# A change to a kernel

A Trainium2 kernel in raw Bass. Each change is traced through the code before it is run; then its result is given, and at the end why.

## The inputs

From the reference program:

~~~python
kernel_name = 'mk_seq_postln_d1_jaxref_r8_ed64c2'
~~~

The reference program's inputs, by name, type and shape:

~~~text
L0_attn_hidden_states: float32 [16, 256, 128]
L0_attn_w_q: float32 [1024, 128]
L0_attn_w_k: float32 [256, 128]
L0_attn_w_v: float32 [256, 128]
L0_attn_w_o: float32 [128, 1024]
L0_attn_w_kgen: float32 [3, 128]
L0_attn_b_kgen: float32 [3]
L0_attn_w_conv: float32 [128, 1, 3]
L0_attn_b_conv: float32 [128]
L0_ffn_wqkv: float32 [2, 128, 1536]
L0_ffn_q_scale: float32 [2, 64]
L0_ffn_k_scale: float32 [2, 64]
L0_ffn_wo: float32 [2, 512, 128]
L0_ffn_ln_g: float32 [2, 128]
L0_ffn_ln_b: float32 [2, 128]
L0_ffn_w1: float32 [2, 128, 682]
L0_ffn_b1: float32 [2, 682]
L0_ffn_w2: float32 [2, 341, 128]
L0_ffn_b2: float32 [2, 128]
~~~

## The kernel

This version passes the check below. Parts that the changes do not touch are left out, as marked.

~~~python
import concourse.bass as bass
from concourse import mybir
from contextlib import ExitStack
import math
import numpy as np
FP32 = mybir.dt.float32
BF16 = mybir.dt.bfloat16
ALU = mybir.AluOpType
ACT = mybir.ActivationFunctionType
AX = mybir.AxisListType
BATCH, SEQ, DIM = 16, 256, 128
P = 128
TILES = SEQ // P
A_HEADS, A_KV, A_HD = 16, 4, 64
# ... lines 15 to 18 left out
LAYERS, F_HEADS, F_HD, WINDOW = 2, 8, 64, 64
INNER = F_HEADS * F_HD
F_HID = int(DIM * 4 * 2 / 3)
LN_EPS = 1e-5
PAIR = 2
TURNS = BATCH // PAIR
A_SLOTS = PAIR * TILES
A_STEPS = A_SLOTS * A_KV
E_RING = 8
EXP_LAG, SUM_LAG, NORM_LAG, PV_LAG, OUT_LAG, LN_LAG = 1, 2, 5, 7, 11, 14
F_GROUPS = 2
F_GH = F_HEADS // F_GROUPS
# ... lines 31 to 41 stand in the diff
F_RING = 4
F_CHUNKS = -(-F_HID // P)
F_ROWS = [min(P, F_HID - P * c) for c in range(F_CHUNKS)]
QK_SCALE = 8.0
MASKED = -1e30
def wait(engine, sem, value):
    if isinstance(value, int) and value <= 0:
        return
    engine.wait_ge(sem, value)
class SharedBanks:
    BEFORE = {"drain2": "drain", "drain": "last", "last": "middle", "middle": "middle", "second": "first", "first": "pre"}
    def __init__(self, order, pre, stride, late):
        assert len(order) % 2 == 0
        self.order, self.pre, self.stride, self.late = order, pre, stride, late
    def bank(self, kind, local, turn):
        if turn == "pre":
            return (self.pre.index((kind, local)) + len(self.pre)) % 2
        return self.order.index((kind, local)) % 2
    def left_out(self, turn, kind, local):
        if kind in self.late:
# ... lines 62 to 64 left out
        return turn in ("drain", "drain2") or turn == "last" and local // (self.stride[kind] // PAIR) >= PAIR
    def before(self, kind, local, turn):
# ... lines 67 to 69 left out
        back, shift, at = self.order.index((kind, local)) - 2, 0, turn
        while True:
            if back < 0:
                at, shift, back = self.BEFORE[at], shift - 1, back + len(self.order)
# ... lines 74 to 76 left out
            if not self.left_out(at, *self.order[back]):
                return (*self.order[back], shift)
            back -= 2
def stage_a_banks():
    order = []
    for s in range(A_STEPS):
        slot, g = divmod(s, A_KV)
        p, tile = divmod(slot, TILES)
# ... lines 85 to 88 left out
        if tile == 1:
            order += [(k, per * (p + 1) + m) for k, per, m in A_PROJECTIONS[g]]
        order.append(("o", s - PV_LAG))
        if g == OUT_LAG % A_KV:
            order.append(("out", (s - OUT_LAG) // A_KV))
    pre = [("xT", 0), ("gate", 0)] + [(k, m) for g in range(A_KV) for k, per, m in A_PROJECTIONS[g]]
    stride = {"xT": PAIR, "gate": PAIR, "k": 2 * PAIR, "q": 4 * PAIR, "v": PAIR, "o": A_STEPS, "out": A_SLOTS}
    return SharedBanks(order, pre, stride, ("o", "out"))
# ... lines 97 to 105 stand in the diff
    for s in range(F_STEPS):
        p, at = divmod(s, F_BATCH)
        for fill in F_FILLS[at]:
            if isinstance(fill, str):
                lag, every = F_LATE[fill]
                order.append((fill, (s - lag) // every))
            else:
                kind, per, m, ahead = fill
# ... lines 114 to 120 stand in the diff
def build(nc, t):
    ctx = ExitStack()
    with ctx:
        def sb(name, shape, dt=FP32):
            return ctx.enter_context(nc.sbuf_tensor(name, shape, dt))
        def sem(name):
            return ctx.enter_context(nc.semaphore(name))
        banks = [ctx.enter_context(nc.psum_tensor(f"bank{i}", [P, 512], FP32)) for i in range(8)]
        x_in = t["x"].rearrange("b (t p) d -> p b t d", p=P)
        x1, x2, x3, x4, x_out = (t[k].rearrange("b (t p) d -> p b t d", p=P) for k in ("x1", "x2", "x3", "x4", "out"))
        ident = sb("ident", [P, P])
# ... lines 132 to 137 left out
        wo = sb("wo", [P, A_HEADS // 2, DIM])
# ... lines 139 to 150 left out
        hT = sb("hT", [P, SEQ])
# ... lines 152 to 161 left out
        oT = [sb(f"oT{r}", [P, A_HEADS // 2, P]) for r in range(2)]
# ... lines 163 to 168 left out
        wof = [sb(f"wof{l}", [P, INNER // P, DIM]) for l in range(LAYERS)]
        w1 = [sb(f"w1_{l}", [P, 2 * F_HID]) for l in range(LAYERS)]
        w2 = [sb(f"w2_{l}", [P, F_CHUNKS, DIM]) for l in range(LAYERS)]
        b1 = [sb(f"b1_{l}", [P, 2, F_CHUNKS]) for l in range(LAYERS)]
        b2 = [sb(f"b2_{l}", [P, DIM]) for l in range(LAYERS)]
        ln_g = [sb(f"ln_g{l}", [P, 1]) for l in range(LAYERS)]
        ln_b = [sb(f"ln_b{l}", [P, 1]) for l in range(LAYERS)]
        rotary = sb("rotary", [P, TILES, 4, F_HD])
        qk_scale = [sb(f"qk_scale{l}", [P, 4, F_HD]) for l in range(LAYERS)]
        table = [sb(f"table{l}", [P, TILES, 4, F_HD]) for l in range(LAYERS)]
        mask32 = sb("mask32", [P, 2 * (P + F_KEYS)])
        mask = sb("mask", [P, 2 * (P + F_KEYS)], BF16)
        ident16 = sb("ident16", [P, P], BF16)
        hn = [sb(f"hn{p}", [P, TILES, DIM]) for p in range(PAIR)]
        fhT = sb("fhT", [P, SEQ])
        sq = [sb(f"sq{r}", [P, INNER]) for r in range(2)]
        on_self = [sb(f"on_self{r}", [P, F_HEADS, F_HD]) for r in range(2)]
        on_partner = [sb(f"on_partner{r}", [P, F_HEADS, F_HD]) for r in range(2)]
        qk = [sb(f"qk{m}", [P, F_HEADS, F_HD]) for m in range(4)]
# ... lines 188 to 201 stand in the diff
        uT = [sb(f"uT{p}", [P, F_CHUNKS, SEQ]) for p in range(PAIR)]
        mn = [sb(f"mn{p}", [P, TILES, DIM]) for p in range(PAIR)]
        res = [sb(f"res{p}", [P, TILES, DIM]) for p in range(PAIR)]
        m_res = [sb(f"m_res{p}", [P, TILES, DIM]) for p in range(PAIR)]
        res1 = [sb(f"res1_{p}", [P, TILES, DIM]) for p in range(PAIR)]
        resb = [sb(f"resb{p}", [P, 2, TILES, DIM]) for p in range(PAIR)]
        yo = [sb(f"yo{p}", [P, TILES, DIM]) for p in range(PAIR)]
        zo = [sb(f"zo{p}", [P, TILES, DIM]) for p in range(PAIR)]
# ... lines 210 to 215 left out
        gate_weights_in, a_weights_in, weights_in = sem("gate_weights_in"), sem("a_weights_in"), sem("weights_in")
        ident_step, consts_set, pool_const = sem("ident_step"), sem("consts_set"), sem("pool_const")
        xn_in = [sem(f"xn{p}_in") for p in range(PAIR)]
        xr_in = [sem(f"xr{p}_in") for p in range(PAIR)]
        xo_out = [sem(f"xo{r}_out") for r in range(2)]
        made = {k: sem(f"{k}_made") for k in A_BANKS.stride}
        read = {k: sem(f"{k}_read") for k in A_BANKS.stride}
        wk_ctx_set, gate_exp, gate_step, conv_step, hT_set = (
            sem(n) for n in ("wk_ctx_set", "gate_exp", "gate_step", "conv_step", "hT_set"))
        scored, max_set, sub_done, exp_done, sum_done, coef_step, normed = (
            sem(n) for n in ("scored", "max_set", "sub_done", "exp_done", "sum_done", "coef_step", "normed"))
        wT_made, wT_read, pv_done = sem("wT_made"), sem("wT_read"), sem("pv_done")
        stats_waited, y_step, eps_added, rstd_set, xo_set = sem("stats_waited"), sem("y_step"), sem("eps_added"), sem("rstd_set"), sem("xo_set")
        f_made = {k: sem(f"f_{k}_made") for k in F_BANKS.stride}
        f_read = {k: sem(f"f_{k}_read") for k in F_BANKS.stride if k not in ("gates", "mix", "values")}
        gelu_done, u_done = sem("gelu_done"), sem("u_done")
        f_read.update(gates=gelu_done, mix=u_done, values=u_done)
        READ_COUNTS = {"gates": (F_CHUNKS, 2), "mix": (F_CHUNKS, 1), "values": (F_CHUNKS, F_CHUNKS)}
        f_o_made, f_o_read = sem("f_o_made"), sem("f_o_read")
        hn_in = [sem(f"hn{p}_in") for p in range(PAIR)]
        res_in = [sem(f"res{p}_in") for p in range(PAIR)]
        mn_in = [sem(f"mn{p}_in") for p in range(PAIR)]
        m_res_in = [sem(f"m_res{p}_in") for p in range(PAIR)]
        res1_in = [sem(f"res1_{p}_in") for p in range(PAIR)]
        f_out = [sem(f"f_out{r}") for r in range(2)]
        m_out = [sem(f"m_out{p}") for p in range(PAIR)]
# ... lines 242 to 256 stand in the diff
                pre()
            body(0, "first")
            with engine.Fori(1, TURNS - 1) as i:
                body(i, "middle")
            body(TURNS - 1, "last")
            body(TURNS, "drain")
        def f_steps(turn):
            for s in range(F_STEPS):
                slot, g = divmod(s, F_GROUPS)
                yield (s, slot, *divmod(slot, TILES), g)
        def f_fills(turn, s):
            p, at = divmod(s, F_BATCH)
            for fill in F_FILLS[at]:
# ... lines 270 to 273 left out
                elif prepares(turn, p, fill[3]):
# ... lines 275 to 281 left out
        def f_exists(turn, s, lag=0):
            if turn in ("first", "second"):
                return F_STEPS * (turn == "second") + s >= lag
            return turn not in ("drain", "drain2") or F_STEPS * (turn == "drain2") + s < lag
        def over_turns(engine, layer, body, pre=None):
# ... lines 287 to 296 left out
        def keys(tile):
            return (P, 0) if tile == 0 else (F_KEYS, P - WINDOW)
# ... lines 299 to 303 left out
        def exists(turn, s, lag=0):
            return not (turn == "first" and s < lag) and not (turn == "drain" and s >= lag)
        def prepares(turn, p, ahead=1):
# ... lines 307 to 331 left out
        def _(sp):
            def load(dst, b, done, x_in=x_in):
                sp.dma_start(dst[:, :, :], x_in[:, bass.ds(b, 1), :, :]).then_inc(done, 16)
            def pre():
# ... lines 336 to 339 left out
                ):
                    sp.dma_start(dst, src).then_inc(gate_weights_in, 16)
# ... lines 342 to 346 left out
                ):
                    sp.dma_start(dst, src).then_inc(a_weights_in, 16)
# ... lines 349 to 354 left out
                ):
                    sp.dma_start(dst, src).then_inc(weights_in, 16)
# ... lines 357 to 378 left out
            def load_shifted(dst, b, done, src):
                x = src[:, bass.ds(b, 1), :, :]
                sp.dma_start(dst[:, :, 0:HALF], x[:, :, :, 0:HALF]).then_inc(done, 16)
                sp.dma_start(dst[1:P, 0, HALF:DIM], x[0:P - 1, :, 0, HALF:DIM]).then_inc(done, 16)
                sp.dma_start(dst[0:1, 1, HALF:DIM], x[P - 1:P, :, 0, HALF:DIM]).then_inc(done, 16)
                sp.dma_start(dst[1:P, 1, HALF:DIM], x[0:P - 1, :, 1, HALF:DIM]).then_inc(done, 16)
            def layer_program(layer):
                src, mid, dst = (x1, x2, x3) if layer == 0 else (x3, x4, x_out)
# ... lines 387 to 390 left out
                def body(i, it, turn):
                    for p in range(PAIR):
                        b, bb = PAIR * i + p, PAIR * it + p
                        if prepares(turn, p, 2):
                            wait(sp, f_made["hT"], bb + 1)
                            load_shifted(hn[p], b + 2, hn_in[p], src)
                        if f_exists(turn, F_BATCH * p, 2 * F_BATCH):
                            for tile in range(TILES):
                                at = TILES * (p - 2) + tile
                                wait(sp, f_read["out"], F_SLOTS * it + at + 1)
                                sp.dma_start(mid[:, bass.ds(b - 2, 1), tile, :], xo[tile][:, :]).then_inc(f_out[tile], 16)
                        if prepares(turn, p, 0):
                            wait(sp, f_read["out"], TILES * (bb - 1))
# ... lines 404 to 408 left out
                        if f_exists(turn, F_BATCH * p, 4 * F_BATCH):
                            if last_layer:
                                wait(sp, z_set, b - 3)
                            else:
                                wait(sp, f_read["down"], bb - 3)
                            sp.dma_start(dst[:, bass.ds(b - 4, 1), :, :], (zo if last_layer else yo)[p][:, :, :]).then_inc(m_out[p], 16)
                        if f_exists(turn, F_BATCH * p, 2 * F_BATCH):
                            wait(sp, f_read["down"], bb - 3)
# ... lines 417 to 424 left out
        @block.gpsimd
        def _(pool):
            pool.memset(ones[:, :], 1.0).then_inc(consts_set, 1)
            pool.memset(halves[:, :], -0.5).then_inc(consts_set, 1)
            pool.memset(eps[:, :], LN_EPS).then_inc(consts_set, 1)
            pool.memset(xT[:, 0:1], 0.0).then_inc(consts_set, 1)
            pool.memset(xT[:, SEQ + 1:SEQ + 2], 0.0).then_inc(consts_set, 1)
# ... lines 432 to 438 stand in the diff
            for l in range(LAYERS):
                for tile in range(TILES):
                    nc.gpsimd.tensor_tensor(out=table[l][:, tile, :, :], in0=rotary[:, tile, :, :], in1=qk_scale[l][:, :, :],
                                            op=ALU.mult).then_inc(tables_set, 1)
            def body(i, turn):
                for s, slot, p, tile, g in steps(i, turn):
                    if exists(turn, s, NORM_LAG):
                        at, ng = divmod(s - NORM_LAG, A_KV)
# ... lines 447 to 449 left out
                        nc.gpsimd.tensor_tensor(
                            out=e[:, :, :, :], in0=e[:, :, :, :],
                            in1=coef[r][:, 2, A_REP * ng:A_REP * (ng + 1), :].unsqueeze(3).broadcast_to([P, A_REP, CHUNKS, CHUNK]),
                            op=ALU.mult).then_inc(normed, 1)
                    if g == (OUT_LAG + 1) % A_KV and exists(turn, s, OUT_LAG + 1):
# ... lines 455 to 458 left out
                        nc.gpsimd.tensor_tensor(out=rstd[r][:, 0:1], in0=mv[r][:, 1:2], in1=eps[:, 0:1], op=ALU.add).then_inc(eps_added, 1)
# ... lines 460 to 464 left out
            def layer_program(layer):
                last_layer = layer == LAYERS - 1
                def sums(it, local, m):
                    index = F_BANKS.stride["qk"] * it + local
                    pool.wait_ge(f_read["qk"], index + 1)
                    wait(pool, f_made["qkT"], index - 3)
                    nc.gpsimd.tensor_tensor(out=qk[m][:, :, :], in0=on_self[m % 2][:, :, :], in1=on_partner[m % 2][:, :, :],
                                            op=ALU.add).then_inc(added, 1)
# ... lines 473 to 479 left out
                def normalise(bb, m):
                    wait(pool, added, 4 * bb + m + 1)
                    nc.gpsimd.tensor_tensor(
                        out=qk[m][:, :, :], in0=qk[m][:, :, :],
                        in1=rnorm[:, F_HEADS * m:F_HEADS * (m + 1)].unsqueeze(2).broadcast_to([P, F_HEADS, F_HD]),
                        op=ALU.mult).then_inc(qk_normed, 1)
# ... lines 486 to 494 left out
                def rstd_of(mv2, out, step, done, stats, count):
                    pool.wait_ge(stats, TILES * (count + 1))
                    nc.gpsimd.tensor_tensor(out=out[:, 0, :], in0=mv2[:, :, 1], in1=eps[:, 0:TILES], op=ALU.add).then_inc(step, 1)
                    pool.wait_ge(step, count + 1)
                    nc.gpsimd.tensor_tensor(out=out[:, 1, :], in0=out[:, 0, :], in1=halves[:, 0:TILES], op=ALU.pow).then_inc(done, 1)
                def residual(i, it, local):
                    p, b, bb, turn_of = local % PAIR, PAIR * i + local, PAIR * it + local, local // PAIR
                    pool.wait_ge(m_res_in[p], 16 * (it + turn_of + 1))
                    wait(pool, f_read["down"], bb - 1)
                    nc.gpsimd.tensor_tensor(out=resb[p][:, 0, :, :], in0=m_res[p][:, :, :],
                                            in1=b2[layer][:, :].unsqueeze(1).broadcast_to([P, TILES, DIM]),
                                            op=ALU.add).then_inc(resb_step, 1)
                    if last_layer:
                        pool.wait_ge(res1_in[p], 16 * (i + turn_of + 1))
                        wait(pool, resb_step, BATCH * layer + 2 * b + 1)
                        nc.gpsimd.tensor_tensor(out=resb[p][:, 1, :, :], in0=resb[p][:, 0, :, :], in1=res1[p][:, :, :],
# ... lines 511 to 516 stand in the diff
                        if local is not None:
                            residual(i, it, local)
                        local = f_late(turn, s, "stats")
                        if local is not None:
                            rstd_of(mmv[local % PAIR], mrstd[local % PAIR], m_eps, m_rstd, m_stats, PAIR * it + local)
                        local = f_late(turn, s, "down")
                        if local is not None and last_layer:
                            rstd_of(zmv[local % PAIR], zrstd[local % PAIR], z_eps, z_rstd, z_stats, PAIR * i + local)
# ... lines 525 to 528 left out
        def _(act):
            def x_transposed(i, local, turn, b):
# ... lines 531 to 533 left out
                nc.scalar.activation(xT[:, 1:SEQ + 1], banks[6 + A_BANKS.bank("xT", local, turn)][:, 0:SEQ], ACT.Copy,
# ... lines 535 to 538 left out
            def projected(kind, i, local, turn, m, pb):
# ... lines 540 to 542 left out
                if kind == "q":
                    nc.scalar.activation(qT[pb][:, 2 * m:2 * m + 2, :], bank[:, :], ACT.Copy, scale=A_HD ** -0.5).then_inc(read[kind], 1)
                elif kind == "k":
                    nc.scalar.activation(kT[pb][:, 2 * m:2 * m + 2, :], bank[:, :], ACT.Copy).then_inc(read[kind], 1)
                else:
                    nc.scalar.activation(v[pb][:, :, :], bank[:, :], ACT.Copy).then_inc(read[kind], 1)
            def pre():
                act.wait_ge(consts_set, N_CONSTS)
# ... lines 551 to 554 left out
            def body(i, turn):
                for s, slot, p, tile, g in steps(i, turn):
                    if exists(turn, s, PV_LAG):
                        n = A_STEPS * i + s - PV_LAG
                        for hp in range(2):
                            act.wait_ge(wT_made, 2 * n + hp + 1)
                            wait(act, pv_done, 2 * (n - 1) + hp + 1)
                            nc.scalar.activation(wT[hp][:, :, :, :], banks[4 + hp][:, :], ACT.Copy).then_inc(wT_read, 1)
# ... lines 563 to 575 left out
                    if exists(turn, s, PV_LAG):
                        n = A_STEPS * i + s - PV_LAG
                        at, og = divmod(s - PV_LAG, A_KV)
                        act.wait_ge(pv_done, 2 * n + 2)
                        wait(act, made["out"], A_SLOTS * i + at - 1)
                        nc.scalar.activation(oT[at % 2][:, 2 * og:2 * og + 2, :],
                                             banks[6 + A_BANKS.bank("o", s - PV_LAG, "middle")][:, 0:2 * P], ACT.Copy).then_inc(read["o"], 1)
            stage_a(act, body, pre)
            def layer_program(layer):
                def prepare(it, kind, local, m, batch, turn):
                    act.wait_ge(f_made[kind], F_BANKS.stride[kind] * it + local + 1)
                    bank = banks[6 + F_BANKS.bank(kind, local, turn)]
                    par = (local // (F_BANKS.stride[kind] // PAIR)) % PAIR
                    if kind == "hT":
                        nc.scalar.activation(fhT[:, :], bank[:, 0:SEQ], ACT.Copy).then_inc(f_read[kind], 1)
                    elif kind == "qk":
                        wait(act, norm_step, 4 * batch + m - 1)
# ... lines 593 to 599 stand in the diff
                        nc.scalar.activation(qkT[par][:, 4 * half:4 * half + 4, P * tile:P * (tile + 1)],
                                             bank[:, :].rearrange("p (m q) -> p m q", m=4), ACT.Copy).then_inc(f_read[kind], 1)
                def pre():
                    if layer == 0:
                        act.wait_ge(f_consts, N_F_CONSTS)
                    for kind, local in F_BANKS.pre:
                        per = F_BANKS.stride[kind] // PAIR
                        prepare(TURNS * layer, kind, local, local % per, PAIR * TURNS * layer + local // per, "pre")
                def body(i, it, turn):
                    for s, slot, p, tile, g in f_steps(turn):
                        n = F_STEPS * it + s
                        if f_exists(turn, s, F_PV_LAG):
                            act.wait_ge(eT_made, n - F_PV_LAG + 1)
                            wait(act, f_o_made, n - F_PV_LAG)
                            nc.scalar.activation(eT[:, :, :], banks[4][:, :], ACT.Copy).then_inc(eT_read, 1)
                            if (s - F_PV_LAG) // F_GROUPS % TILES == 1:
                                nc.scalar.activation(eT_back[WINDOW:P, :, :], banks[5][0:WINDOW, :], ACT.Copy).then_inc(back_read, 1)
                        if f_exists(turn, s, F_EXP_LAG):
                            n_keys, _ = keys((s - F_EXP_LAG) // F_GROUPS % TILES)
# ... lines 619 to 632 stand in the diff
                                    name, col = ("gates", SEQ * c) if c < F_CHUNKS - 1 else ("mix", SEQ)
                                    act.wait_ge(f_made[name], bb + 1)
                                    nc.scalar.activation(ge[c][0:rows, :], banks[6 + F_BANKS.bank(name, local, "middle")][0:rows, col:col + SEQ],
                                                         ACT.Gelu, bias=b1[layer][0:rows, 1, c:c + 1]).then_inc(gelu_done, 1)
                            elif kind in ("hT", "qk", "v", "qkT"):
                                prepare(it, kind, local, m, PAIR * it + p + ahead, turn)
                over_turns(act, layer, body, pre)
            for layer in range(LAYERS):
                layer_program(layer)
        @block.vector
        def _(dve):
            def gate_weights(b):
                dve.wait_ge(read["xT"], b + 1)
                wait(dve, made["gate"], b)
                nc.vector.tensor_scalar(wk_ctx[:, :], wkgen[:, :], ctx_sum[:, 0:1], None, ALU.mult).then_inc(wk_ctx_set, 1)
            def gate_logit(b, local, turn):
# ... lines 649 to 651 left out
                nc.vector.scalar_tensor_tensor(gate[:, 0, :], banks[6 + A_BANKS.bank("gate", local, turn)][:, 0:KS], 1.0 / SEQ,
                                               bkgen[:, :], ALU.mult, ALU.add).then_inc(read["gate"], 1)
            def convolution(b):
                nc.vector.tensor_scalar(conv[:, 0, :], xT[:, 1:SEQ + 1], wconv[:, 1:2], bconv[:, 0:1],
                                        ALU.mult, ALU.add).then_inc(conv_step, 1)
                dve.wait_ge(conv_step, 3 * b + 1)
                nc.vector.scalar_tensor_tensor(conv[:, 1, :], xT[:, 0:SEQ], wconv[:, 0:1], conv[:, 0, :],
                                               ALU.mult, ALU.add).then_inc(conv_step, 1)
                dve.wait_ge(conv_step, 3 * b + 2)
                nc.vector.scalar_tensor_tensor(conv[:, 2, :], xT[:, 2:SEQ + 2], wconv[:, 2:3], conv[:, 1, :],
                                               ALU.mult, ALU.add).then_inc(conv_step, 1)
            def gated(b):
# ... lines 664 to 666 left out
                nc.vector.reciprocal(gate[:, 3, :], gate[:, 2, :]).then_inc(gate_step, 1)
                dve.wait_ge(gate_step, GATE_STEPS * b + 2)
                nc.vector.tensor_reduce(gate_sum[:, :], gate[:, 3, :], AX.X, ALU.add).then_inc(gate_step, 1)
# ... lines 670 to 672 left out
                nc.vector.tensor_scalar(hT[:, :], conv[:, 2, :], gate_sum[:, 0:1], 1.0 / KS,
                                        ALU.mult, ALU.mult).then_inc(hT_set, 1)
            def pre():
                dve.wait_ge(gate_weights_in, 16 * N_GATE_WEIGHTS)
                dve.wait_ge(consts_set, N_CONSTS)
# ... lines 678 to 698 left out
            def summed(i, turn, s):
                if exists(turn, s, SUM_LAG):
# ... lines 701 to 703 left out
                    nc.vector.tensor_reduce(sums[at % 2][:, A_REP * gg:A_REP * (gg + 1), :], E[(s - SUM_LAG) % E_RING][:, :, :, :],
                                            AX.X, ALU.add).then_inc(sum_done, 1)
                    if gg == A_KV - 1:
                        factors(A_SLOTS * i + at, at % 2)
            def body(i, turn):
                for s, slot, p, tile, g in steps(i, turn):
# ... lines 710 to 739 left out
                    if g == OUT_LAG % A_KV and exists(turn, s, OUT_LAG):
# ... lines 741 to 744 left out
                        nc.vector.tensor_tensor(y[r][:, :], banks[6 + A_BANKS.bank("out", at, "middle")][:, 0:DIM],
                                                xr[(at // TILES) % 2][:, at % TILES, :], ALU.add).then_inc(read["out"], 1)
# ... lines 747 to 751 left out
                    if g == LN_LAG % A_KV and exists(turn, s, LN_LAG):
# ... lines 753 to 756 left out
                        nc.vector.tensor_scalar(xo[r][:, :], y[r][:, :], mv[r][:, 0:1], rstd[r][:, 1:2],
                                                ALU.subtract, ALU.mult).then_inc(xo_set, 1)
            stage_a(dve, body, pre)
            dve.wait_ge(tables_set, LAYERS * TILES)
            nc.vector.tensor_copy(mask[:, :], mask32[:, :]).then_inc(f_consts, 1)
            nc.vector.tensor_copy(ident16[:, :], ident[:, :]).then_inc(f_consts, 1)
            def layer_program(layer):
                last_layer = layer == LAYERS - 1
                HALF = F_HD // 2
                def rotate(it, local, m, turn):
# ... lines 767 to 775 left out
                    nc.vector.tensor_tensor(on_partner[m % 2][:, :, HALF:F_HD], bank[:, :, 0:HALF], tab(1, HALF, F_HD),
                                            ALU.mult).then_inc(f_read["qk"], 1)
                    nc.vector.tensor_reduce(norm2[:, 0, F_HEADS * m:F_HEADS * (m + 1)],
                                            sq[m % 2][:, :].rearrange("p (h d) -> p h d", h=F_HEADS), AX.X, ALU.add).then_inc(norm_step, 1)
# ... lines 780 to 803 left out
                def mlp_fill(kind, i, it, local):
                    par, b, bb, turn_of = local % PAIR, PAIR * i + local, PAIR * it + local, local // PAIR
                    bank = banks[6 + F_BANKS.bank(kind, local, "middle")]
                    dve.wait_ge(f_made[kind], bb + 1)
                    if kind == "mT":
                        nc.vector.tensor_scalar(hT2[par][:, :], bank[:, 0:SEQ], ln_g[layer][:, 0:1], ln_b[layer][:, 0:1],
                                                ALU.mult, ALU.add).then_inc(f_read["mT"], 1)
# ... lines 811 to 815 left out
                    if kind == "down":
                        dve.wait_ge(resb_step, BATCH * layer + 2 * b + 2 if last_layer else bb + 1)
                        if not last_layer:
                            wait(dve, m_out[par], 16 * (it + turn_of))
                        nc.vector.tensor_tensor(yo[par][:, :, :], bank[:, 0:TILES * DIM].rearrange("p (t d) -> p t d", t=TILES),
                                                resb[par][:, 1 if last_layer else 0, :, :], ALU.add).then_inc(f_read["down"], 1)
                        if last_layer:
                            dve.wait_ge(f_read["down"], bb + 1)
                            stats(yo[par], zstat[par], zmv[par], z_bn, z_stats, b)
# ... lines 825 to 827 left out
                def body(i, it, turn):
                    for s, slot, p, tile, g in f_steps(turn):
                        n = F_STEPS * it + s
                        if f_exists(turn, s):
                            n_keys, _ = keys(tile)
                            e, m = fE[s % F_RING], fmx[s % 2]
                            both = [banks[2 * (s % 2) + k][:, 0:2 * n_keys].rearrange("p (a k) -> p a k", a=2) for k in range(2)]
                            dve.wait_ge(f_scored, n + 1)
                            for k in range(2):
                                nc.vector.tensor_reduce(m[:, k, :], both[k], AX.X, ALU.max).then_inc(f_max, 1)
                            wait(dve, eT_made, n - F_RING + 1)
                            for k in range(2):
                                dve.wait_ge(f_max, 2 * n + k + 1)
# ... lines 841 to 856 stand in the diff
                            if kind == "out":
                                at = local
                                j, r = F_SLOTS * it + at, at % 2
                                dve.wait_ge(f_made["out"], j + 1)
                                dve.wait_ge(res_in[(at // TILES) % PAIR], 16 * (it + at // TILES // PAIR + 1))
                                wait(dve, f_out[r], 16 * (2 * it + at // 2))
                                nc.vector.tensor_tensor(xo[r][:, :], banks[6 + F_BANKS.bank("out", at, "middle")][:, 0:DIM],
                                                        res[(at // TILES) % PAIR][:, at % TILES, :], ALU.add).then_inc(f_read["out"], 1)
                            if kind in ("mT", "mix", "values", "down"):
                                mlp_fill(kind, i, it, local)
                        local = f_late(turn, s, "stats")
                        if local is not None:
                            par = local % PAIR
                            dve.wait_ge(mn_in[par], 64 * (it + local // PAIR + 1))
                            stats(mn[par], mstat[par], mmv[par], m_bn, m_stats, PAIR * it + local)
# ... lines 872 to 875 left out
                        if local is not None and last_layer:
                            par = local % PAIR
                            dve.wait_ge(z_rstd, PAIR * i + local + 1)
                            wait(dve, m_out[par], 16 * (it + local // PAIR))
# ... lines 880 to 887 left out
        def _(pe):
# ... lines 889 to 900 left out
            def project(kind, i, local, turn, m, b):
# ... lines 902 to 904 left out
                for k in range(2):
                    dst = bank[:, 256 * k:256 * (k + 1)]
# ... lines 907 to 913 left out
            def pre():
                pe.wait_ge(gate_weights_in, 16 * N_GATE_WEIGHTS)
                pe.wait_ge(consts_set, N_CONSTS)
# ... lines 917 to 921 left out
            def body(i, turn):
                for s, slot, p, tile, g in steps(i, turn):
                    late = exists(turn, s, PV_LAG)
# ... lines 925 to 958 left out
                    if late:
                        n = A_STEPS * i + s - PV_LAG
                        at, og = divmod(s - PV_LAG, A_KV)
# ... lines 962 to 985 left out
            def layer_program(layer):
                free = lambda kind, local, it, turn: bank_free(pe, F_BANKS, f_read, kind, local, it, turn)
                def prepare(it, kind, local, m, batch, turn):
                    par = (local // (F_BANKS.stride[kind] // PAIR)) % PAIR
                    bank = banks[6 + F_BANKS.bank(kind, local, turn)]
                    free(kind, local, it, turn)
                    if kind == "hT":
                        pe.wait_ge(hn_in[par], 64 * (it + local // PAIR + 1))
                        for tt in range(TILES):
                            ins = nc.tensor.transpose(bank[:, P * tt:P * (tt + 1)], hn[par][:, tt, :], ident[:, :])
                    elif kind in ("qk", "v"):
                        tile, k = divmod(m, 2) if kind == "qk" else (m, 2)
                        pe.wait_ge(f_read["hT"], batch + 1)
                        ins = nc.tensor.matmul(bank[:, :], fhT[:, P * tile:P * (tile + 1)], wqkv[layer][:, INNER * k:INNER * (k + 1)],
                                               start=True, stop=True)
                    else:
                        pe.wait_ge(qk_normed, F_BANKS.stride[kind] * it + local + 1)
                        flat = qk[m][:, :, :].rearrange("p h d -> p (h d)")
# ... lines 1004 to 1006 left out
                    ins.then_inc(f_made[kind], 1)
                def mlp_fill(kind, it, local):
                    par, bb = local % PAIR, PAIR * it + local
# ... lines 1010 to 1017 left out
                    if kind == "gates":
                        pe.wait_ge(f_read["mT"], bb + 1)
# ... lines 1020 to 1027 left out
                    if kind == "down":
                        pe.wait_ge(u_done, F_CHUNKS * (bb + 1))
                        for tile in range(TILES):
                            for c, rows in enumerate(F_ROWS):
                                ins = nc.tensor.matmul(bank[:, DIM * tile:DIM * (tile + 1)],
                                                       uT[par][0:rows, c, P * tile:P * (tile + 1)], w2[layer][0:rows, c, :],
                                                       start=(c == 0), stop=(c == F_CHUNKS - 1))
                    ins.then_inc(f_made[kind], 1)
                def pre():
                    if layer == 0:
                        pe.wait_ge(weights_in, 16 * N_WEIGHTS)
                        pe.wait_ge(f_consts, N_F_CONSTS)
                        pe.wait_ge(read["out"], BATCH * TILES)
                    else:
                        pe.wait_ge(f_read["down"], BATCH * layer)
                    for kind, local in F_BANKS.pre:
                        per = F_BANKS.stride[kind] // PAIR
                        prepare(TURNS * layer, kind, local, local % per, PAIR * TURNS * layer + local // per, "pre")
                def body(i, it, turn):
                    for s, slot, p, tile, g in f_steps(turn):
                        n = F_STEPS * it + s
                        late = f_exists(turn, s, F_PV_LAG)
# ... lines 1050 to 1056 stand in the diff
                            if late_tile == 1:
                                wait(pe, f_o_read, n - F_PV_LAG)
                                wait(pe, back_read, F_GROUPS * (PAIR * it + late_slot // TILES) + late_g)
                            for h in range(F_GH):
                                ins = nc.tensor.transpose(banks[4][:, P * h:P * (h + 1)], e[:, h % 2, h // 2, own:own + P], ident[:, :])
                            if late_tile == 1:
                                for h in range(F_GH):
                                    ins = nc.tensor.transpose(banks[5][0:WINDOW, P * h:P * (h + 1)], e[:, h % 2, h // 2, 0:own], ident[:, :])
                            ins.then_inc(eT_made, 1)
                        if f_exists(turn, s):
                            n_keys, first_key = keys(tile)
                            if g == 0:
                                pe.wait_ge(f_read["qkT"], 4 * (PAIR * it + p) + 2 * tile + 2)
                            wait(pe, f_sub, n - 1)
                            m0 = 2 * P * tile
                            for k in range(2):
                                nc.tensor.matmul(banks[2 * (s % 2) + k][:, 0:2 * n_keys], ident16[:, :], mask[:, m0:m0 + 2 * n_keys],
                                                 start=True, stop=False)
                            for h in range(F_GH):
                                head = F_GH * g + h
                                lo = F_HD * (h % 2)
                                ins = nc.tensor.matmul(
                                    banks[2 * (s % 2) + h % 2][:, n_keys * (h // 2):n_keys * (h // 2 + 1)],
                                    qkT[p][lo:lo + F_HD, head // 2, P * tile:P * (tile + 1)],
                                    qkT[p][lo:lo + F_HD, 4 + head // 2, first_key:first_key + n_keys],
                                    start=False, stop=(h >= 2))
                            ins.then_inc(f_scored, 1)
                        if late:
                            bank = banks[5]
                            wait(pe, f_o_read, n - F_PV_LAG)
                            if late_g == 0:
                                pe.wait_ge(f_read["v"], 2 * (PAIR * it + late_slot // TILES) + late_tile + 1)
# ... lines 1089 to 1122 stand in the diff
                layer_program(layer)
def rotary_tables():
    f32 = np.float32
    half = np.arange(0, F_HD, 2, dtype=f32)
    inv_freq = f32(1.0) / np.power(f32(10000.0), half / f32(F_HD)).astype(f32)
    tok = np.arange(SEQ, dtype=f32)
    freqs = tok[:, None] * inv_freq[None, :]
    freqs = np.concatenate([freqs, freqs], axis=-1)
    base = (half + f32(0.4 * F_HD)) / f32(1.4 * F_HD)
# ... lines 1132 to 1135 left out
    sin = sin * np.where(np.arange(F_HD) < F_HD // 2, -1.0, 1.0)
# ... lines 1137 to 1167 left out
~~~

## The check

Each version is built for the chip and then run in the instruction-level simulator with its race detector on. The run must end, and the outputs must be finite and agree with the reference within bounds. A version can fail by a data race, a semaphore race, a deadlock, NaN or inf, wrong values, a read of memory that it has not written, or a refusal by the build. The simulator fills memory that was never written with NaN and refuses most reads of bytes that still belong to an earlier tile.

## Change 1, to the kernel above

~~~diff
--- before.py
+++ after.py
@@ -31,11 +31,11 @@
 F_SLOTS = PAIR * TILES
 F_STEPS = F_SLOTS * F_GROUPS
 F_BATCH = TILES * F_GROUPS
-F_EXP_LAG, F_PV_LAG = 1, 3
+F_EXP_LAG, F_SUM_LAG, F_NORM_LAG, F_PV_LAG = 1, 2, 3, 4
 F_LATE = {
-    "oT": (5, F_GROUPS), "out": (6, F_GROUPS),
+    "out": (6, F_GROUPS),
     "stats": (10, F_BATCH), "norm": (11, F_BATCH), "mT": (12, F_BATCH),
-    "gates": (13, F_BATCH), "mix": (13, F_BATCH), "residual": (13, F_BATCH), "values": (15, F_BATCH),
+    "gates": (13, F_BATCH), "mix": (13, F_BATCH), "residual": (13, F_BATCH), "values": (14, F_BATCH),
     "down": (16, F_BATCH), "z": (17, F_BATCH),
 }
 F_KEYS = P + WINDOW
@@ -97,9 +97,9 @@
 A_PROJECTIONS = {0: [], 1: [("k", 2, 0), ("k", 2, 1), ("q", 4, 0)], 2: [("q", 4, 1), ("q", 4, 2)], 3: [("q", 4, 3), ("v", 1, 0)]}
 F_FILLS = {
     0: ["down", "mT", "out", ("qk", 4, 0, 1)],
-    1: [("qkT", 4, 2, 0), ("qkT", 4, 3, 0), "oT", ("qk", 4, 1, 1), "gates", "mix"],
-    2: [("v", 2, 0, 1), ("v", 2, 1, 1), "out", ("qk", 4, 2, 1)],
-    3: ["oT", ("qkT", 4, 0, 1), ("qkT", 4, 1, 1), "values", ("qk", 4, 3, 1), ("hT", 1, 0, 2)],
+    1: [("qkT", 4, 2, 0), ("qkT", 4, 3, 0), ("qk", 4, 1, 1), "gates", "mix"],
+    2: ["values", "out", ("qk", 4, 2, 1)],
+    3: [("qkT", 4, 0, 1), ("qkT", 4, 1, 1), ("v", 2, 0, 1), ("v", 2, 1, 1), ("qk", 4, 3, 1), ("hT", 1, 0, 2)],
 }
 def stage_f_banks():
     order = []
@@ -114,7 +114,7 @@
                 order.append((kind, per * (p + ahead) + m))
     prepared = [f for at in range(F_BATCH) for f in F_FILLS[at] if not isinstance(f, str) and f[3] == 1]
     pre = [("hT", 0)] + [(k, m) for kind in ("qk", "v", "qkT") for k, per, m, _ in prepared if k == kind] + [("hT", 1)]
-    late = ("oT", "out", "mT", "gates", "mix", "values", "down")
+    late = ("out", "mT", "gates", "mix", "values", "down")
     stride = {"hT": PAIR, "qk": 4 * PAIR, "v": 2 * PAIR, "qkT": 4 * PAIR, **{k: F_STEPS // F_LATE[k][1] for k in late}}
     return SharedBanks(order, pre, stride, late)
 A_BANKS, F_BANKS = stage_a_banks(), stage_f_banks()
@@ -188,14 +188,14 @@
         norm2 = sb("norm2", [P, 2, 4 * F_HEADS])
         rnorm = sb("rnorm", [P, 4 * F_HEADS])
         qkT = [probs[:, 2 * p:2 * p + 2, :].rearrange("p r (m q) -> p (r m) q", q=SEQ) for p in range(PAIR)]
-        v1s = [sb(f"v1s{p}", [P, TILES, F_HEADS, F_HD + 1]) for p in range(PAIR)]
+        f_v = [sb(f"f_v{p}", [P, TILES, F_HEADS, F_HD]) for p in range(PAIR)]
         fE = [probs[:, 4 + r, 0:F_GH * F_KEYS].rearrange("p (k a n) -> p k a n", k=2, a=2) for r in range(F_RING)]
         fmx = [sb(f"fmx{r}", [P, 2, 2]) for r in range(2)]
         eT = sb("eT", [P, F_GH, P])
         eT_back = sb("eT_back", [P, F_GH, P])
-        f_rsum = sb("f_rsum", [P, F_GH])
-        o_nat = [sb(f"o_nat{r}", [P, F_HEADS, F_HD]) for r in range(2)]
-        foT = sb("foT", [P, INNER // P, P])
+        f_sum = [sb(f"f_sum{r}", [P, 2, 2]) for r in range(2)]
+        f_rsum = [sb(f"f_rsum{r}", [P, 2, 2]) for r in range(2)]
+        foT = [sb(f"foT{r}", [P, INNER // P, P]) for r in range(2)]
         hc = [sb(f"hc{p}", [P, TILES, DIM]) for p in range(PAIR)]
         hT2 = [sb(f"hT2_{p}", [P, SEQ]) for p in range(PAIR)]
         ge = [sb(f"ge{c}", [P, SEQ]) for c in range(F_CHUNKS)]
@@ -242,15 +242,15 @@
         tables_set, f_consts = sem("tables_set"), sem("f_consts")
         squared, norm_step, guarded, added, rnorm_set, qk_normed = (
             sem(n) for n in ("squared", "norm_step", "guarded", "added", "rnorm_set", "qk_normed"))
-        f_scored, f_max, f_sub, f_exp, eT_made, eT_read, back_read, f_rsum_set, f_x_set = (
-            sem(n) for n in ("f_scored", "f_max", "f_sub", "f_exp", "eT_made", "eT_read", "back_read", "f_rsum_set", "f_x_set"))
+        f_scored, f_max, f_sub, f_exp, f_sum_set, f_rsum_set, f_normed, eT_made, eT_read, back_read = (
+            sem(n) for n in ("f_scored", "f_max", "f_sub", "f_exp", "f_sum_set", "f_rsum_set", "f_normed", "eT_made", "eT_read", "back_read"))
         m_bn, m_stats, m_eps, m_rstd, hc_set, resb_step = (
             sem(n) for n in ("m_bn", "m_stats", "m_eps", "m_rstd", "hc_set", "resb_step"))
         z_bn, z_stats, z_eps, z_rstd, z_set = (sem(n) for n in ("z_bn", "z_stats", "z_eps", "z_rstd", "z_set"))
         block = ctx.enter_context(nc.Block())
         COEF_STEPS = 7
         N_GATE_WEIGHTS, N_A_WEIGHTS, N_WEIGHTS = 5, 5, 2 + LAYERS * (6 + 3 * F_CHUNKS + 6)
-        N_CONSTS, N_F_CONSTS = 5, 9
+        N_CONSTS, N_F_CONSTS = 5, 7
         GATE_STEPS = 3
         def stage_a(engine, body, pre=None):
             if pre:
@@ -432,7 +432,6 @@
             for p in range(PAIR):
                 pool.memset(hn[p][0:1, 0, DIM // 2:DIM], 0.0).then_inc(f_consts, 1)
                 pool.memset(mn[p][0:1, 0, DIM // 2:DIM], 0.0).then_inc(f_consts, 1)
-                pool.memset(v1s[p][:, :, :, F_HD:F_HD + 1], 1.0).then_inc(f_consts, 1)
             pool.memset(eT_back[0:WINDOW, :, :], 0.0).then_inc(f_consts, 1)
             pool.wait_ge(consts_set, N_CONSTS)
             pool.wait_ge(weights_in, 16 * N_WEIGHTS)
@@ -511,6 +510,14 @@
                                                 op=ALU.add).then_inc(resb_step, 1)
                 def body(i, it, turn):
                     for s, slot, p, tile, g in f_steps(turn):
+                        if f_exists(turn, s, F_NORM_LAG):
+                            n = F_STEPS * it + s - F_NORM_LAG
+                            n_keys, _ = keys((s - F_NORM_LAG) // F_GROUPS % TILES)
+                            e = fE[(s - F_NORM_LAG) % F_RING][:, :, :, 0:n_keys]
+                            pool.wait_ge(f_rsum_set, n + 1)
+                            nc.gpsimd.tensor_tensor(out=e, in0=e,
+                                                    in1=f_rsum[(s - F_NORM_LAG) % 2][:, :, :].unsqueeze(3).broadcast_to([P, 2, 2, n_keys]),
+                                                    op=ALU.mult).then_inc(f_normed, 1)
                         if prepares(turn, p):
                             prepare(PAIR * it + p + 1, it, F_GROUPS * tile + g, 4 * (p + 1))
                         local = f_late(turn, s, "residual")
@@ -593,7 +600,7 @@
                         nc.scalar.activation(sq[m % 2][:, :], bank[:, :], ACT.Square).then_inc(squared, 1)
                     elif kind == "v":
                         wait(act, f_o_made, 4 * (batch - 1))
-                        nc.scalar.activation(v1s[par][:, m, :, 0:F_HD], bank[:, :].rearrange("p (h d) -> p h d", h=F_HEADS),
+                        nc.scalar.activation(f_v[par][:, m, :, :], bank[:, :].rearrange("p (h d) -> p h d", h=F_HEADS),
                                              ACT.Copy).then_inc(f_read[kind], 1)
                     else:
                         tile, half = divmod(m, 2)
@@ -619,14 +626,13 @@
                             e = fE[(s - F_EXP_LAG) % F_RING]
                             act.wait_ge(f_sub, n - F_EXP_LAG + 1)
                             nc.scalar.activation(e[:, :, :, 0:n_keys], e[:, :, :, 0:n_keys], ACT.Exp).then_inc(f_exp, 1)
+                        if f_exists(turn, s, F_PV_LAG):
+                            at, og = divmod(s - F_PV_LAG, F_GROUPS)
+                            act.wait_ge(f_o_made, n - F_PV_LAG + 1)
+                            wait(act, f_made["out"], F_SLOTS * it + at - 1)
+                            nc.scalar.activation(foT[at % 2][:, 2 * og:2 * og + 2, :], banks[5][:, 0:2 * P], ACT.Copy).then_inc(f_o_read, 1)
                         for kind, local, m, ahead in f_fills(turn, s):
-                            if kind == "oT":
-                                j = F_SLOTS * it + local
-                                act.wait_ge(f_made["oT"], j + 1)
-                                wait(act, f_made["out"], j)
-                                nc.scalar.activation(foT[:, :, :], banks[6 + F_BANKS.bank("oT", local, "middle")][:, :],
-                                                     ACT.Copy).then_inc(f_read["oT"], 1)
-                            elif kind == "mix":
+                            if kind == "mix":
                                 par, bb = local % PAIR, PAIR * it + local
                                 wait(act, u_done, F_CHUNKS * bb)
                                 for c, rows in enumerate(F_ROWS):
@@ -841,16 +847,14 @@
                                 ins = nc.vector.tensor_tensor(e[:, k, :, 0:n_keys], both[k],
                                                               m[:, k, :].unsqueeze(2).broadcast_to([P, 2, n_keys]), ALU.subtract)
                             ins.then_inc(f_sub, 1)
-                        if f_exists(turn, s, F_PV_LAG):
-                            at, og = divmod(s - F_PV_LAG, F_GROUPS)
-                            j = F_SLOTS * it + at
-                            view = banks[5][:, 0:F_GH * (F_HD + 1)].rearrange("p (h d) -> p h d", h=F_GH)
-                            dve.wait_ge(f_o_made, n - F_PV_LAG + 1)
-                            nc.vector.reciprocal(f_rsum[:, :].unsqueeze(2), view[:, :, F_HD:F_HD + 1]).then_inc(f_rsum_set, 1)
-                            dve.wait_ge(f_rsum_set, n - F_PV_LAG + 1)
-                            wait(dve, f_made["oT"], j - 1)
-                            nc.vector.tensor_tensor(o_nat[at % 2][:, F_GH * og:F_GH * (og + 1), :], view[:, :, 0:F_HD],
-                                                    f_rsum[:, :].unsqueeze(2).broadcast_to([P, F_GH, F_HD]), ALU.mult).then_inc(f_o_read, 1)
+                        if f_exists(turn, s, F_SUM_LAG):
+                            nn, r = n - F_SUM_LAG, (s - F_SUM_LAG) % 2
+                            n_keys, _ = keys((s - F_SUM_LAG) // F_GROUPS % TILES)
+                            dve.wait_ge(f_exp, nn + 1)
+                            nc.vector.tensor_reduce(f_sum[r][:, :, :], fE[(s - F_SUM_LAG) % F_RING][:, :, :, 0:n_keys], AX.X, ALU.add).then_inc(f_sum_set, 1)
+                            dve.wait_ge(f_sum_set, nn + 1)
+                            wait(dve, f_normed, nn - 1)
+                            nc.vector.reciprocal(f_rsum[r][:, :, :], f_sum[r][:, :, :]).then_inc(f_rsum_set, 1)
                         for kind, local, m, ahead in f_fills(turn, s):
                             if kind == "qk":
                                 rotate(it, local, m, turn)
@@ -1050,7 +1054,7 @@
                         late_slot, late_g = divmod(s - F_PV_LAG, F_GROUPS)
                         late_p, late_tile = (late_slot // TILES) % PAIR, late_slot % TILES
                         if late:
-                            pe.wait_ge(f_exp, n - F_PV_LAG + 1)
+                            pe.wait_ge(f_normed, n - F_PV_LAG + 1)
                             wait(pe, eT_read, n - F_PV_LAG)
                             e = fE[(s - F_PV_LAG) % F_RING]
                             own = keys(late_tile)[0] - P
@@ -1089,34 +1093,28 @@
                             pe.wait_ge(eT_read, n - F_PV_LAG + 1)
                             if late_tile == 1:
                                 pe.wait_ge(back_read, F_GROUPS * (PAIR * it + late_slot // TILES) + late_g + 1)
-                            for h in range(F_GH):
-                                dst = bank[:, (F_HD + 1) * h:(F_HD + 1) * (h + 1)]
-                                ins = nc.tensor.matmul(dst, eT[:, h, :], v1s[late_p][:, late_tile, F_GH * late_g + h, :],
-                                                       start=True, stop=(late_tile == 0))
-                                if late_tile == 1:
-                                    ins = nc.tensor.matmul(dst, eT_back[:, h, :], v1s[late_p][:, 0, F_GH * late_g + h, :],
-                                                           start=False, stop=True)
+                            for pair in range(F_GH // 2):
+                                for back in range(late_tile + 1):
+                                    for hh in range(2):
+                                        h = 2 * pair + hh
+                                        ins = nc.tensor.matmul(bank[F_HD * hh:F_HD * (hh + 1), P * pair:P * (pair + 1)],
+                                                               f_v[late_p][:, late_tile - back, F_GH * late_g + h, :],
+                                                               (eT_back if back else eT)[:, h, :], start=(back == 0), stop=(back == late_tile))
                             ins.then_inc(f_o_made, 1)
                         for kind, local, m, ahead in f_fills(turn, s):
                             if kind in ("hT", "qk", "v", "qkT"):
                                 prepare(it, kind, local, m, PAIR * it + p + ahead, turn)
                                 continue
                             free(kind, local, it, turn)
-                            if kind not in ("oT", "out"):
+                            if kind != "out":
                                 mlp_fill(kind, it, local)
                                 continue
                             j = F_SLOTS * it + local
                             bank = banks[6 + F_BANKS.bank(kind, local, "middle")]
-                            if kind == "oT":
-                                pe.wait_ge(f_o_read, F_GROUPS * j + F_GROUPS)
-                                flat = o_nat[local % 2][:, :, :].rearrange("p h d -> p (h d)")
-                                for m in range(INNER // P):
-                                    ins = nc.tensor.transpose(bank[:, P * m:P * (m + 1)], flat[:, P * m:P * (m + 1)], ident[:, :])
-                            else:
-                                pe.wait_ge(f_read["oT"], j + 1)
-                                for m in range(INNER // P):
-                                    ins = nc.tensor.matmul(bank[:, 0:DIM], foT[:, m, :], wof[layer][:, m, :],
-                                                           start=(m == 0), stop=(m == INNER // P - 1))
+                            pe.wait_ge(f_o_read, F_GROUPS * j + F_GROUPS)
+                            for m in range(INNER // P):
+                                ins = nc.tensor.matmul(bank[:, 0:DIM], foT[local % 2][:, m, :], wof[layer][:, m, :],
+                                                       start=(m == 0), stop=(m == INNER // P - 1))
                             ins.then_inc(f_made[kind], 1)
                 over_turns(pe, layer, body, pre)
             for layer in range(LAYERS):
~~~

### Trace

1. The hunks in order.
 - Lags: new `F_SUM_LAG` 2 and `F_NORM_LAG` 3, `F_PV_LAG` 3 to 4; "oT" leaves `F_LATE`; "values" 15 to 14.
 - `F_FILLS`: "oT" is gone, "values" moves to position 2, "v" to position 3; banks 6/7 are re-dealt. `late` drops "oT".
 - Buffers: `v1s` becomes `f_v` (64 columns), `o_nat` is gone, `foT` is doubled, `f_sum` and `f_rsum` are two-slot.
 - Semaphores: `f_sum_set` and `f_normed` in, `f_x_set` out; `N_F_CONSTS` 9 to 7.
 - Pool: the ones memset is gone; an in-place multiply of `fE` is added.
 - ACT: "v" goes to `f_v`; bank 5 is copied to `foT`; "oT" is gone.
 - DVE: row sum and reciprocal replace the post-PV normalisation.
 - PE: transposes wait on `f_normed`; PV gives transposed output; "oT" is gone.

2. Constants. Pool does two memsets for each of two p, plus `eT_back`: 5. DVE adds `mask` and `ident16`: 7. This equals `N_F_CONSTS`. Space shrinks: `v1s` to `f_v` saves 256 B, `o_nat` saves 4096 B, `foT` adds 2048 B, the small tiles add 48 B.

3. Is the ring of four `fE` slots too short for lag 4? Step n writes slot n%4, last used by step n-4. DVE first does `wait(dve, eT_made, n - F_RING + 1)`, count n-3, so step n-4 has been transposed. PE does that transpose at its own step n, ahead of scoring, after `pe.wait_ge(f_normed, n - F_PV_LAG + 1)`. The pool multiply of n-4 is first in pool step n-1 and waits for the reciprocal from DVE step n-2. Every edge points to an earlier step or to an earlier place in step n. For n=4 the counts are eT_made 1, f_normed 1, f_rsum_set 1. No cycle here.

4. Ordering on one slot's data. DVE sums after `dve.wait_ge(f_exp, nn + 1)`; the reciprocal follows `dve.wait_ge(f_sum_set, nn + 1)`, which the same-engine read-after-write warning in the Trainium skill's VectorE page calls for. Pool waits `f_rsum_set` n+1, hence sum and exp are both complete before it overwrites `e`. The multiply spans exactly the `n_keys` columns that PE reads: `own` is 0 for tile 0 and 64 for tile 1, and own+128 is n_keys. Pool operands are all SBUF, and dims [P,2,2,n] match `f_rsum` [P,2,2].

5. Can `f_rsum[r]` be overwritten early? The reciprocal of nn waits `f_normed` nn-1, so the multiply of nn-2, last user of that slot, is complete. Can `f_sum[r]`? In steady state the eT_made wait at DVE step n implies f_normed n-3, hence the reciprocal of n-4 = nn-2. In the drain the scoring block is absent: for nn = N-2 the slot's last reader is the reciprocal N-4 on the same queue, two DVE steps earlier. The wait on `f_sum_set` in the DVE step between, which follows a later sum, covers that pair. It is a read followed by a write on one engine: the VectorE page gives a start only after the pipe empties, and its warning concerns stale reads after writes. The reciprocal has sampled four elements long before the reduction emits; low risk.

6. Pool liveness. Pool step n begins by waiting for DVE step n-1, then `sums` waits `f_read["qk"]` from DVE step n. DVE step n's sum waits for the multiply of n-4 at the start of pool step n-1, for which pool must finish step n-2, needing DVE rotations and stats only of step n-2. No circle. The internals of pool `prepare` are left out; the diff does not alter them.

7. Bank 5 writers and readers. PV puts `bank[64*hh:64*hh+64, 128*pair:...]`: lhsT is [128 keys, 64], rhs [128 keys, 128], so M=64 at partition 0 or 64, a legal column start. Could one group's `start` erase another's bits? For late_tile 1 the order is pair 0: start at quadrants 0-1, start at quadrants 2-3, then the two accumulations; only then pair 1. The Trainium skill's PSUM page clears bits over the bank times the written quadrants, and pair 0 is closed by then, its data kept. The interleaving is sound.

8. Layout. Column block 2*og+pair, partition 64*hh+d equals flat index 64*(4*og+2*pair+hh)+d, the head-major order `wof` chunks expect. `eT_back` rows 0-63 are zero and meet `f_v[..., 0, ...]` rows 64-127, the window keys; the tile index `late_tile - back` is right. The scaling by the reciprocal sum is per query row before transposing, the same value as before.

9. Bank 5 order. PE waits `f_o_read` n-4 before PV, and before the back transposes for tile 1. ACT raises it once per step after `f_o_made` n-3. ACT's back copy is covered by the PE wait on `back_read`. ACT in step n copies eT first, which lets PV run, then awaits PV: the order is right. The two ACT blocks sit on either side of exp, which needs DVE step n-1 only.

10. `foT`. ACT waits `f_made["out"]` j-1, so slot j-2 has been consumed. For n=12, j=4: out count 3, that is out 2, issued at step 2*2+6=10. "out" j runs at step 2j+6; its second half is PV step 2j+1, at PE step 2j+5, and `f_o_read` 2j+2 counts it. At s=0 mid-loop, divmod(-4,2) gives (-2,0), so slot 0 and og 0, consistent.

11. `f_v`. ACT at step 4p+3 writes batch p+1 after `f_o_made` 4p, meaning batch p-1, the slot's last user, is through PV 4p-1. That PV is at PE step 4p+3, ahead of fills. First reader: step 4p+8 with `f_read["v"]`. At the old position 2, lag 4 would have closed a cycle; the move to position 3 removes it.

12. Shared banks. Per batch: down, mT, out, qk0, qkT2, qkT3, qk1, gates, mix, values, out, qk2, qkT0, qkT1, v0, v1, qk3, hT: 18, so 36 per turn, even; `pre` has 10, ending on bank 1. Lag residues mod 4 agree: values 14→2, out 6→0 and 2, gates 13→1. values follows gates on bank 1, waiting gelu_done 3*bb+2 from ACT's previous step. The next out follows mix, needing one `u_done` from DVE's previous step; qk2 follows values, whose DVE turn precedes it. v0 and v1 follow qkT0 and qkT1, freed by ACT in the same list order. No engine's list inverts another's. Locals of "values" stay -3 and -2, so the first and drain handling keeps its ranges; parts of `left_out` and `before` are left out.

13. "values" one step earlier: DVE needs gelu, finished in ACT's position-1 turn; "mix", which already writes that batch's `uT`, stays at 13, so `uT` reuse is no tighter. Layer 1 continues all counts (n=64 with f_normed 64), after PE waits `f_read["down"]` 16.

14. No failing step was found. The riskiest access is the pool's in-place multiply of `fE` in a full ring, closed by `f_rsum_set` before it, and `f_normed` then `eT_made` after it. The residual doubt is the unprinted bank helper. The forecast is a pass.

Verdict before the run: it passes the check (chance of passing: 88 in 100).

### Result

The version passed the check.

## Why change 1 passed

A near version deadlocked:

~~~text
DeadlockException: Deadlock detected!
simulate(): machine quiescent with 6 timeline(s) still parked — deadlock:
  Core 0: ACT waits for PE, PE waits for ACT.
  The program has branches, so an instruction said to be still to come may never run.
  Core 0: ACT is stuck at I-2924 (Activation, kernel.py:603): f_o_made (Sem165) is 3 and must be >= 4. PE I-9726 (Matmult, kernel.py:1100) would add 1, but comes 31 instructions after I-9689, where PE is stuck; 60 more instructions would add to it.
[cut]
~~~

From that version to this one:

~~~diff
--- before.py
+++ after.py
@@ -36,5 +36,5 @@
     "out": (6, F_GROUPS),
     "stats": (10, F_BATCH), "norm": (11, F_BATCH), "mT": (12, F_BATCH),
-    "gates": (13, F_BATCH), "mix": (13, F_BATCH), "residual": (13, F_BATCH), "values": (15, F_BATCH),
+    "gates": (13, F_BATCH), "mix": (13, F_BATCH), "residual": (13, F_BATCH), "values": (14, F_BATCH),
     "down": (16, F_BATCH), "z": (17, F_BATCH),
 }
@@ -99,6 +99,6 @@
     0: ["down", "mT", "out", ("qk", 4, 0, 1)],
     1: [("qkT", 4, 2, 0), ("qkT", 4, 3, 0), ("qk", 4, 1, 1), "gates", "mix"],
-    2: [("v", 2, 0, 1), ("v", 2, 1, 1), "out", ("qk", 4, 2, 1)],
-    3: [("qkT", 4, 0, 1), ("qkT", 4, 1, 1), "values", ("qk", 4, 3, 1), ("hT", 1, 0, 2)],
+    2: ["values", "out", ("qk", 4, 2, 1)],
+    3: [("qkT", 4, 0, 1), ("qkT", 4, 1, 1), ("v", 2, 0, 1), ("v", 2, 1, 1), ("qk", 4, 3, 1), ("hT", 1, 0, 2)],
 }
 def stage_f_banks():
@@ -194,5 +194,5 @@
         eT = sb("eT", [P, F_GH, P])
         eT_back = sb("eT_back", [P, F_GH, P])
-        f_sum = sb("f_sum", [P, 2, 2])
+        f_sum = [sb(f"f_sum{r}", [P, 2, 2]) for r in range(2)]
         f_rsum = [sb(f"f_rsum{r}", [P, 2, 2]) for r in range(2)]
         foT = [sb(f"foT{r}", [P, INNER // P, P]) for r in range(2)]
@@ -852,8 +852,8 @@
                             n_keys, _ = keys((s - F_SUM_LAG) // F_GROUPS % TILES)
                             dve.wait_ge(f_exp, nn + 1)
-                            nc.vector.tensor_reduce(f_sum[:, :, :], fE[(s - F_SUM_LAG) % F_RING][:, :, :, 0:n_keys], AX.X, ALU.add).then_inc(f_sum_set, 1)
+                            nc.vector.tensor_reduce(f_sum[r][:, :, :], fE[(s - F_SUM_LAG) % F_RING][:, :, :, 0:n_keys], AX.X, ALU.add).then_inc(f_sum_set, 1)
                             dve.wait_ge(f_sum_set, nn + 1)
                             wait(dve, f_normed, nn - 1)
-                            nc.vector.reciprocal(f_rsum[r][:, :, :], f_sum[:, :, :]).then_inc(f_rsum_set, 1)
+                            nc.vector.reciprocal(f_rsum[r][:, :, :], f_sum[r][:, :, :]).then_inc(f_rsum_set, 1)
                         for kind, local, m, ahead in f_fills(turn, s):
                             if kind == "qk":
~~~

The place that decides it is reuse of `f_v[par]`. ACT writes "v" only after `wait(act, f_o_made, 4 * (batch - 1))`. For batch 2 that count is 4, so PV of step 3 must be complete; with `F_PV_LAG` 4, PE issues it at step 7, ahead of the fills.

The near version kept "v" at position 2, so batch 2's "v" came at step 6, where PE has issued only PV 0 to 2. The message agrees: ACT at I-2924 has `f_o_made` 3 and needs 4, and PE is stuck 31 instructions before the increment. PE's own wait is cut off. Likely it is the bank wait of "out" at step 6: in that fill order "out" takes v0's bank two places later, and needs ACT's read of v0.

Here `("v", 2, 0, 1), ("v", 2, 1, 1)` stand at position 3. ACT's wait at step 7 meets a PV that precedes PE's fills, and ACT's eT copy and bank 5 copy also precede its own fills. In the starting kernel lag 3 put PV 3 at step 6, so position 2 was safe there. The rule comes from the code: an instruction that raises a count must come, in its own queue, before any instruction that waits on the one that needs that count.

The trace in hindsight. Step 11 decided it: it gave `f_o_made` 4p, PV 4p-1 at PE step 4p+3, and said position 2 with lag 4 "would have closed a cycle", which the near run shows. Step 2 is false in "`v1s` to `f_v` saves 256 B": one column over 2 tiles and 8 heads at 4 bytes is 64 B, over two buffers 128 B. The total still shrinks. Step 5 overstates its ground in "a start only after the pipe empties": the page that it names also says that a next op that is not held starts earlier. Step 8 misstates which rows meet: rows 64-127 of `eT_back`, not its zero rows, meet rows 64-127 of `f_v[..., 0, ...]`. Step 6 leaned on the left-out `prepare` of Pool, and step 12 on the partly left-out `left_out` and `before`; the pass settles both for the simulator. Step 5's drain pair on `f_sum` drew no report: the `f_sum_set` wait in the DVE step between covers it.

To carry over. When a pipeline lag grows by one, recompute for each wait on that stage's counter the step at which the count is reached, and check that the waiting fill is not placed in an earlier step whose bank the producer's queue needs.
